# A change to a kernel

A Trainium2 kernel in raw Bass for eight cores. Each change is traced through the code before it is run; then its result is given, and at the end why.

## The inputs

From the reference program:

~~~python
kernel_name = 'mk_macaron_d1_jaxref_1024_7c04f3'
~~~

The reference program's inputs, by name, type and shape, before any split over the cores:

~~~text
L0_attn_x: float32 [16, 2048, 1024]
L0_attn_Wq: float32 [1024, 1024]
L0_attn_Wk: float32 [1024, 1024]
L0_attn_Wv: float32 [1024, 1024]
L0_attn_Wproj: float32 [1024, 1024]
L0_attn_lq1: float32 [64]
L0_attn_lk1: float32 [64]
L0_attn_lq2: float32 [64]
L0_attn_lk2: float32 [64]
L0_ffn_Wq: float32 [1024, 1024]
L0_ffn_bq: float32 [1024]
L0_ffn_Wk: float32 [1024, 1024]
L0_ffn_bk: float32 [1024]
L0_ffn_Wv: float32 [1024, 1024]
L0_ffn_bv: float32 [1024]
L0_ffn_Wr: float32 [1024, 16]
L0_ffn_br: float32 [16]
L0_ffn_Wo: float32 [256, 1024]
L0_ffn_bo: float32 [1024]
~~~

## The kernel

This version passes the check below. Parts that the changes do not touch are left out, as marked.

~~~python
import itertools
import math
import numpy as np
import ml_dtypes
import concourse.bass as bass
import concourse.mybir as mybir
from concourse.bass_utils import run_bass_kernel_spmd
F32 = mybir.dt.float32
BF16 = mybir.dt.bfloat16
U32 = mybir.dt.uint32
AF = mybir.ActivationFunctionType
ALU = mybir.AluOpType
AX = mybir.AxisListType
S = 2048
D = 1024
NT = 16
NC = 8
NB = 2
HD = 64
NH = 8
FK = 4
# ... lines 22 to 27 left out
def _rope_tables():
    dim = HD
    inv_freq = 1.0 / 10000.0 ** (np.arange(0, dim, 2, dtype=np.float32) / dim)
    t = np.arange(S, dtype=np.float32)
    freqs = np.outer(t, inv_freq)
    return np.cos(freqs).astype(np.float32), np.sin(freqs).astype(np.float32)
def _consts():
# ... lines 35 to 43 left out
    c["router"] = np.concatenate([
        (h[:, None] < h[None, :]).astype(np.float32), np.eye(16, dtype=np.float32),
        np.tile(np.arange(FK, dtype=np.float32)[None, :], (16, 1)), np.ones((16, 128), np.float32),
# ... lines 47 to 52 left out
        self.at = None
    def on(self, sem):
        self.count[sem.name] = self.count.get(sem.name, 0) + 1
        self.at = (sem, self.count[sem.name])
        return sem, 1
class Mem:
    def __init__(self, nc):
        self.x_io = nc.dram_tensor("x", [NB * S, D], F32, kind="ExternalInput").ap()
        self.y_io = nc.dram_tensor("y", [NB * S, D], F32, kind="ExternalOutput").ap()
# ... lines 62 to 73 left out
        self.qhat_d = nc.dram_tensor("qhat_d", [S, D], BF16, kind="Internal").ap()
        self.khat_d = nc.dram_tensor("khat_d", [S, D], BF16, kind="Internal").ap()
        self.vhat_d = nc.dram_tensor("vhat_d", [S, NH * 129], BF16, kind="Internal").ap()
        sbuf = lambda n, s, d: nc.alloc_sbuf_tensor(n, list(s), d).ap()
        self.x_res = sbuf("x_res", [128, NT * D], F32)
        self.reg_a = sbuf("reg_a", [128, NC * S], BF16)
# ... lines 80 to 82 left out
        self.vstrips = sbuf("vstrips", [128, 4160], BF16)
# ... lines 84 to 89 left out
        self.pt = sbuf("pt", [128, 2048], BF16)
        self.zstrip = sbuf("zstrip", [128, NT * 256], BF16)
# ... lines 92 to 105 left out
        ps = nc.alloc_psum_tensor("ps", [128, 4096], F32).ap()
        self.pb = [ps[:, i * 512:(i + 1) * 512] for i in range(8)]
        self.pwide = [ps[:, i * 1024:(i + 1) * 1024] for i in range(4)]
        self.psc = self.pwide[1:4]
# ... lines 110 to 115 left out
        self.ones16 = self.c32[:, 16:32]
        st = self.stats
        self.ln_mr, self.ln_lv, self.ln_r = (st[:, c0:c0 + 16] for c0 in (104, 120, 288))
# ... lines 119 to 122 left out
        vs = self.vstrips.bitcast(F32)
        self.acc = (self.scr2, vs[:, 0:1024])
# ... lines 125 to 129 left out
        (self.r_l1, self.r_l2, self.r_l, self.r_nmx, self.r_gt, self.r_eq, self.r_rank, self.r_sel, self.r_z, self.r_rz,
         self.r_ec, self.r_ds, self.r_ge, self.r_rg, self.r_gate, self.r_nws) = (col(488 + i) for i in range(16))
        self.r_hot, self.r_hotg = col(504, 4), col(508, 4)
        self.r_junk, self.r_junk2, self.r_diag, self.r_row = (col(512 + 16 * i, 16) for i in range(4))
        self.r_l1b, self.r_l12 = col(293), col(294)
        zf = self.zstrip.bitcast(F32)
        self.r_wrT = (self.scr[0:16, :], vs[0:16, 1024:2048])
        self.r_prod = zf[0:16, 0:1024]
        self.bo_row = (self.reg_a.bitcast(F32)[0:1, 4096:5120], self.big_b.bitcast(F32)[0:1, 0:1024])
# ... lines 139 to 146 stand in the diff
        self.ln_slots = (self.vprod2[:, 0:D], self.vprod[:, 0:D])
        self.ln_first_slots = [self.qk_strm[:, i * D:(i + 1) * D] for i in range(8)]
        scr12 = self.scr12.bitcast(BF16)
        self.p_ffn = ([scr12[:, i * 1024:(i + 1) * 1024] for i in range(4)] + [self.pt[:, 0:1024], self.pt[:, 1024:2048]],
                      [self.reg_a[:, i * 1024:(i + 1) * 1024] for i in range(6)])
        self.q_turned = [self.qk_strm[:, i * 1024:(i + 1) * 1024] for i in range(4)] + [
            self.wo[:, i * 1024:(i + 1) * 1024] for i in range(2)]
        self.mean_tmp = [self.wo.bitcast(F32)[:, i * 256:(i + 1) * 256] for i in range(2)]
        self.z_tiles = [self.zstrip[:, i * 1024:(i + 1) * 1024] for i in range(4)]
# ... lines 156 to 161 left out
        self.x_early = [ra[:, c0:c0 + D] for c0 in (3072, 5120, 6144, 7168)]
        a = nc.alloc_semaphore
        self.d_setup = a("d_setup")
        self.d_rope = a("d_rope")
        self.d_x = [a(f"d_x{i}") for i in range(NT)]
        self.d_early = [a(f"d_early{i}") for i in range(NT - EARLY_FROM)]
        self.d_y = [a(f"d_y{i}") for i in range(NT)]
        self.d_ln = [a(f"d_ln{i}") for i in range(2)]
        self.d_first = [a(f"d_first{i}") for i in range(8)]
# ... lines 171 to 177 stand in the diff
        self.d_qk = [a(f"d_qk{i}") for i in range(4)]
        self.d_v = [a(f"d_v{i}") for i in range(2)]
        self.d_qT = [a(f"d_qT{i}") for i in range(6)]
        self.d_vl = [a(f"d_vl{i}") for i in range(4)]
        self.d_zT = [a(f"d_zT{i}") for i in range(2)]
        self.d_wp = a("d_wp")
        self.dve = a("dve")
        self.act = a("act")
        self.pool = a("pool")
# ... lines 187 to 191 left out
        for n in ("diag", "row", "nmx", "soft", "hot", "idx", "rows", "ds", "ge", "sum", "hotg", "hotb", "cols", "gb",
# ... lines 193 to 196 left out
        self.fs, self.fe, self.fa, self.ff, self.fo, self.fr = a("fs"), a("fe"), a("fa"), a("ff"), a("fo"), a("fr")
# ... lines 198 to 205 left out
    def pair_weights(self, w, hp):
        c0 = (2 * w + hp) * S
        return self.reg_a[:, c0:c0 + 1024]
    def values(self, kt):
        return self.big_b[:, kt * V_COLS:kt * V_COLS + NH * 129]
    def ln2_turned(self, tt):
        if tt >= 9:
            return self.reg_a.rearrange("p (c t) -> p c t", c=NC)[:, :, tt * 128:(tt + 1) * 128]
        at = self.pt[:, (tt - 7) * 1024:(tt - 6) * 1024] if tt >= 7 else self.values(NT - 1 - tt)[:, 0:1024]
        return at.rearrange("p (c t) -> p c t", c=NC)
    def ln_input(self, L, i):
        tt = ln_tile(L, i)
        return self.x_early[tt - EARLY_FROM] if L == 3 and tt >= EARLY_FROM else self.x_tile(tt)
# ... lines 219 to 226 stand in the diff
    (NH - 1, p, side) for side in range(2) for p in range(NH)]
CORE_BLOCKS = [(i, kt) for i, (d, p, side) in enumerate(CORE_TILES) for kt in range(QT_PAIRS[d][side] + 1)]
CORE_GROUPS = len(CORE_BLOCKS) // GROUP
PAIR_GROUPS = CORE_GROUPS // NH
VALUE_LOADS = [(0, 0), (0, 3), (0, 7), (1, 12)]
QUARTERS = 4 * NT
OUT_LAG = 12
LAST = 16 * (NH - 1)
LAST_QUARTERS = dict(zip((0, 2, 4, 5, 6, 7, 8, 9, 10, 11, 12, 13), range(8 * (NH - 1) - OUT_LAG, QUARTERS - 8)))
MEANS_BESIDE = 12
LAST_PIECES = {s: [j] for j, s in enumerate((1, 3, 5, 7, 8, 11, 12, 13, 14), 8 * (NH - 3) - 5)}
# ... lines 238 to 245 left out
    d, p, side = CORE_TILES[i]
# ... lines 247 to 253 left out
    d, p, side = CORE_TILES[i]
# ... lines 255 to 258 left out
def tiles_from(n):
    return [i for i, kt in group_blocks(CORE_BLOCKS, n) if kt == 0] if n >= 0 else []
def group_blocks(blocks, n):
    return blocks[n * GROUP:(n + 1) * GROUP]
CORE_RING = [("scores", 0), ("scores", 1), ("scores", 2)]
for _n in range(0, CORE_GROUPS, 2):
    CORE_RING += [("scores", _m) for _m in (_n + 3, _n + 4) if _m < CORE_GROUPS]
    CORE_RING += [("out", quarter_before(_i)) for _m in (_n - 1, _n) for _i in tiles_from(_m)
                  if quarter_before(_i) is not None]
CORE_RING += [("out", quarter_before(_i)) for _i in tiles_from(CORE_GROUPS - 1) if quarter_before(_i) is not None]
LATE_QUARTERS = range(sum(kind == "out" for kind, _ in CORE_RING), QUARTERS)
CORE_RING += [("out", _e) for _e in LATE_QUARTERS]
CORE_AT = {e: i for i, e in enumerate(CORE_RING)}
# ... lines 272 to 279 stand in the diff
NEXT_ORDER = list(range(EARLY_FROM, NT)) + list(range(EARLY_FROM))
ONES = [(i, i + 1) for i in range(NT)]
TWOS = [(i, i + 2) for i in range(0, NT, 2)]
LN_GROUPS = [g for b in range(NB) for g in (TWOS[:7] + ONES[14:] if b else ONES, TWOS, TWOS[:7] + ONES[14:])]
def rstd_count(L, tt):
    return sum(len(g) for g in LN_GROUPS[:L]) + sum(lo <= tt for lo, hi in LN_GROUPS[L])
# ... lines 286 to 292 stand in the diff
    return k.ln_slots[i % 2] if L else k.ln_first_slots[i % 8]
def ln_landed(k, L, i):
    return (k.d_ln[i % 2], 16 * (8 * (L - 1) + i // 2 + 1)) if L else (k.d_first[i % 8], 16 * (i // 8 + 1))
def ln_tile(L, i):
    if L % 3 == 2:
        return QT_ORDER[i]
    return NEXT_ORDER[i] if L == 3 else i
def pe_program(t, k):
    for b in range(NB):
# ... lines 302 to 307 left out
def pe_means(t, k, R, lo, hi):
    L = 3 * (R // 2) + 2
    for o in range(lo, hi):
        t.wait_ge(k.s_rstd, rstd_count(L, o))
        rstd = k.ln_r[:, o:o + 1].broadcast_to([128, 16])
        for half in range(2):
            i = t.matmul(k.pb[half][0:16, 0:512], rstd, k.x_tile(QT_ORDER[o])[:, half * 512:(half + 1) * 512],
                         start=False, stop=(o == NT - 1))
            if o == NT - 1:
                i.then_inc((k.s_half, k.s_mean)[half], 1)
def pe_router(t, k, R):
    r = k.route
    small = k.pb[5]
    one16, one128 = k.r_one[:, 0:16], k.r_one
    if R == 0:
        for tt in range(NT):
            t.wait_ge(k.s_rstd, tt + 1)
            rstd = k.ln_r[:, tt:tt + 1].broadcast_to([128, 16])
            for half in range(2):
                i = t.matmul(k.pb[6 + half][0:16, 0:512], rstd, k.x_tile(tt)[:, half * 512:(half + 1) * 512],
                             start=(tt == 0), stop=(tt == NT - 1))
        i.then_inc(k.s_mean, 1)
# ... lines 330 to 336 stand in the diff
    t.matmul(small[0:16, 0:1], k.ones16, k.mr_col, start=True, stop=True).then_inc(k.s_mean, 1)
    t.matmul(small[0:16, 16:32], one16, k.r_diag, start=True, stop=True)._wait_ge(r["diag"], R + 1).then_inc(r["row"], 1)
    t.matmul(k.pb[4][:, 0:4], k.r_h128, k.r_hot, start=True, stop=True)._wait_ge(r["hot"], R + 1).then_inc(r["idx"], 1)
    t.matmul(small[0:16, 32:33], one16, k.r_ge, start=True, stop=True)._wait_ge(r["ge"], R + 1).then_inc(r["sum"], 1)
    cols = k.pb[6]
    for i in range(3):
        t.matmul(cols[:, 4 + 4 * i:8 + 4 * i], k.r_bias[i], k.r_hot, start=True, stop=True)
    t.matmul(cols[:, 0:4], one128, k.r_hotg, start=True, stop=True)._wait_ge(r["hotg"], R + 1).then_inc(r["cols"], 1)
LN2_RUNS = [[(0, 4)], [(4, 7), (7, 8)], [(8, 9), (9, 12)], [(12, 16)]]
def ln2_run(k, ch, lo, hi):
    if hi - lo == 1:
        return k.ln2_turned(lo)[:, ch, :]
    if lo >= 9:
        return k.reg_a[:, ch * S + lo * 128:ch * S + hi * 128]
    return k.big_b.rearrange("p (t c) -> p t c", t=NT)[:, NT - hi:NT - lo, ch * 128:(ch + 1) * 128][:, ::-1, :]
def pe_ffn_qkv(t, k, f, L):
    second = f % 2
    for u, (w, hp, qb) in enumerate(itertools.product(range(2), range(2), range(4))):
        if qb == 0:
            t.wait_ge(k.wpair, 4 * f + 2 * w + hp + 1)
        if w == 0 and hp == 0 and L:
# ... lines 358 to 364 left out
        if u == 4:
            t.wait_ge(k.d_wo, 16 * (f + 1))
            t.wait_ge(k.route["gbv"], f + 1)
            for half in range(2):
                for h in range(2):
                    i = t.matmul(k.pb[6 + half][0:1, 0:512], k.gbv[:, h:h + 1],
                                 k.wo[:, h * 1024 + half * 512:h * 1024 + (half + 1) * 512],
                                 start=(h == 0), stop=(h == 1))
            i.then_inc(k.route["crow"], 1)
        if u == 6:
            t.wait_ge(k.route["crow_ev"], f + 1)
            for half in range(2):
                i = t.matmul(k.pb[6 + half], k.ones_row_f32, k.bo_row[second][:, half * 512:(half + 1) * 512],
                             start=True, stop=True)
            i.then_inc(k.route["bias"], 1)
        for ch in range(NC):
            wp = k.pair_weights(w, hp)[:, ch * 128:(ch + 1) * 128]
            if second:
                for lo, hi in LN2_RUNS[qb]:
                    i = t.matmul(k.pb[u % 4][:, (lo - 4 * qb) * 128:(hi - 4 * qb) * 128], wp, ln2_run(k, ch, lo, hi),
                                 start=(ch == 0 and lo == 4 * qb), stop=(ch == NC - 1 and hi == 4 * qb + 4))
            else:
                i = t.matmul(k.pb[u % 4], wp, k.big_b[:, ch * S + qb * 512:ch * S + (qb + 1) * 512],
                             start=(ch == 0), stop=(ch == NC - 1))
# ... lines 389 to 392 left out
    for tt in range(NT):
# ... lines 394 to 397 left out
        for ch in range(NC):
            normed = k.ln2_turned(tt)[:, ch, :] if second else k.big_b[:, ch * S + tt * 128:ch * S + (tt + 1) * 128]
            i = t.matmul(k.pb[tt % 4][:, 0:256], normed,
                         wv[:, :, ch * 64:(ch + 1) * 64], start=(ch == 0), stop=(ch == NC - 1))
        i.then_inc(k.fv, 1)
    t.wait_ge(k.fv_ev, 16 * (f + 1))
    t.wait_ge(k.vinit, f + 1)
def ffn_released(t, k, f, at):
    if at < 2:
        return
    if at == 2:
        t.wait_ge(k.xb, 16 * (f + 1))
        return
    kind, n = FFN_RING[at - 3]
# ... lines 412 to 453 stand in the diff
        for m in (n + 3, n + 4):
            if m < FFN_GROUPS:
                scores(m)
# ... lines 457 to 471 stand in the diff
    for i in range(2):
        t.wait_ge(k.d_aw[i], 128 * (b + 1))
    t.wait_ge(k.wv, 8 * (b + 1))
    def project(tt, wb, bank):
        for fc in range(NC):
            for half in range(2):
                i = t.matmul(bank[:, half * 512:(half + 1) * 512], k.reg_a[:, fc * S + tt * 128:fc * S + (tt + 1) * 128],
                             wb[:, fc * D + half * 512:fc * D + (half + 1) * 512],
                             start=(fc == 0), stop=(fc == NC - 1))
        return i
    weights = (k.big_b[:, 0:NC * D], k.big_b[:, NC * D:2 * NC * D], k.wselg)
    for u in range(3 * NT):
        tt, w = u // 3, u % 3
        if w == 0:
            t.wait_ge(*ln_landed(k, L, tt))
# ... lines 487 to 494 stand in the diff
            t.wait_ge(k.fr, 16 * f + 16)
        if u >= 4:
            before, kind = (u - 4) // 3, (u - 4) % 3
            if kind == 2:
                t.wait_ge(k.av_ev, 16 * b + before + 1)
            else:
                t.wait_ge(k.ap_sq, 32 * b + 2 * before + kind + 1)
        project(tt, weights[w], k.pwide[u % 4]).then_inc(k.av if w == 2 else k.ap, 1)
# ... lines 503 to 519 left out
def pe_attn_core(t, k, b):
    n0 = CORE_GROUPS * b
    def scores(n):
        pw = core_buffer(k, "scores", n)
        core_released(t, k, b, CORE_AT["scores", n])
        for j, (m, kt) in enumerate(group_blocks(CORE_BLOCKS, n)):
            d, p, side = CORE_TILES[m]
            slot = q_slot(d, side)
            if kt == 0 and p == 0:
# ... lines 529 to 532 left out
            for hi in range(2):
                i = t.matmul(pw[:, hi * 512 + j * 128:hi * 512 + (j + 1) * 128],
                             k.reg_a[hi * 64:(hi + 1) * 64, p * S + kt * 128:p * S + (kt + 1) * 128],
                             k.q_turned[slot][hi * 64:(hi + 1) * 64, p * 128:(p + 1) * 128],
                             start=True, stop=True, tile_position=(hi * 64, 0))
        i.then_inc(k.cs, 1)
    def attend(n):
        t.wait_ge(k.ce, n0 + n + 1)
        for j, (m, kt) in enumerate(group_blocks(CORE_BLOCKS, n)):
            d, p, side = CORE_TILES[m]
            last = kt == QT_PAIRS[d][side]
            if kt == 0:
# ... lines 545 to 549 left out
            if p == 0 and side == 0 and (d, kt) in VALUE_LOADS:
                t.wait_ge(k.d_vl[VALUE_LOADS.index((d, kt))], 16 * (b + 1))
            if last:
                t.wait_ge(k.cm, 128 * b + m + 1)
            for hi in range(2):
                c0 = hi * 512 + j * 128
                i = t.matmul(k.pb[m % 2][:, hi * 129:(hi + 1) * 129], k.p_core[n % 6][:, c0:c0 + 128],
                             k.values(kt)[:, p * 129:(p + 1) * 129],
                             start=(kt == 0 and hi == 0), stop=(last and hi == 1))
# ... lines 559 to 570 left out
    for e in LATE_QUARTERS:
        if e == QUARTERS - 4:
            t.wait_ge(k.cf, 128 * (b + 1))
            t.wait_ge(k.s_beside, 4 * MEANS_BESIDE * (b + 1))
            for half in range(2):
                t.matmul(k.pb[half][0:16, 0:512], k.ones16, k.acc[1][:, half * 512:(half + 1) * 512],
# ... lines 577 to 581 left out
def act_setup(s, k):
    w, cst = k.wts, k.cst
    for dst, src in [
        (k.tri_bf, cst["tri_bf"][:, :]), (k.sm[:, 0:292], cst["router"][:, :]), (k.pcol, cst["pcol"][:, :]),
        (k.r_br, w["ffn_br"][:, :]),
        (k.r_bias[0].rearrange("p (a d) -> p a d", a=2), w["ffn_bq"][:, None, :].broadcast_to([16, 2, FDH])),
        (k.r_bias[1].rearrange("p (a d) -> p a d", a=2), w["ffn_bk"][:, None, :].broadcast_to([16, 2, FDH])),
        (k.r_bias[2].rearrange("p (a d) -> p a d", a=2), w["ffn_bv"][:, None, :].broadcast_to([16, 2, FDH])),
        (k.rows[:, 0:64], w["lq1"][None, :].broadcast_to([128, 64])),
        (k.rows[:, 64:128], w["lk1"][None, :].broadcast_to([128, 64])),
        (k.rows[:, 128:192], w["lq2"][None, :].broadcast_to([128, 64])),
        (k.rows[:, 192:256], w["lk2"][None, :].broadcast_to([128, 64])),
# ... lines 594 to 597 left out
def act_program(s, k):
    c = Order()
    act_setup(s, k)
    for b in range(NB):
# ... lines 602 to 618 left out
def act_rstd_log(s, k, c, L, group):
    lo, hi = group
    s.activation(out=k.ln_lv[:, lo:hi], in_=k.ln_var[:, lo:hi], func=AF.Ln, bias=k.lneps_col)._wait_ge(
        k.s_var, 16 * L + hi).then_inc(*c.on(k.s_log))
def act_rstd_exp(s, k, c, L, group):
    lo, hi = group
    s.activation(out=k.ln_r[:, lo:hi], in_=k.ln_lv[:, lo:hi], func=AF.Exp, scale=-0.5)._wait_ge(
# ... lines 626 to 635 left out
def act_ffn_weights(s, k, c, f):
    for w, hp in itertools.product(range(2), range(2)):
        c0 = (4 * w + 2 * hp) * 512
        s.copy(k.pair_weights(w, hp).rearrange("p (c s d) -> p s c d", c=NC, s=2),
               k.wsel[:, c0:c0 + 1024].rearrange("p (s c d) -> p s c d", s=2, c=NC))._wait_ge(
                   k.d_sel[2 * w + hp], 32 * (f + 1)).then_inc(*c.on(k.wpair))
def act_ffn_values(s, k, c, f):
    for tt in range(NT):
        s.copy(k.vstrips.rearrange("p (h t c) -> p h t c", h=FK, t=NT)[:, :, tt, 0:64],
               k.pb[tt % 4][:, 0:256].rearrange("p (h c) -> p h c", h=FK))._wait_ge(
                   k.fv, 16 * f + tt + 1).then_inc(*c.on(k.fv_ev))
def act_ffn_attn(s, k, c, f):
# ... lines 648 to 654 stand in the diff
            k.fs, FFN_GROUPS * f + n + 1).then_inc(*c.on(k.fe))
        if n in log_at:
            act_rstd_log(s, k, c, L, log_at[n])
        if n - 2 in log_at:
            act_rstd_exp(s, k, c, L, log_at[n - 2])
    for n in sorted(log_at):
        if n >= FFN_GROUPS:
            act_rstd(s, k, c, L, log_at[n])
    for lo, hi in groups:
        if hi - lo == 1 and (lo, hi) not in log_at.values():
            act_rstd(s, k, c, L, (lo, hi))
def qkv_f32(k, tt, w):
    c0 = (tt % 2) * 2048 + w * 1024
    return k.qk_strm.bitcast(F32)[:, c0:c0 + 1024]
def act_attn_qkv(s, k, c, b):
    sq = (k.scr, k.scr2)
    for tt in range(NT):
        for w in range(2):
            n = 32 * b + 2 * tt + w
            pw = k.pwide[(3 * tt + w) % 4]
            if n >= 4:
                s.wait_ge(k.ap_norm, n - 3)
            s.copy(qkv_f32(k, tt, w), pw)._wait_ge(k.ap, n + 1).then_inc(*c.on(k.ap_copy))
            if n >= 2:
                s.wait_ge(k.ap_ms, n - 1)
            s.activation(out=sq[w][:, 0:D], in_=pw, func=AF.Square).then_inc(*c.on(k.ap_sq))
# ... lines 681 to 689 left out
        s.copy(k.v_rows[tt % 2].rearrange("p (h c) -> p h c", h=NH)[:, :, 0:128],
               k.pwide[(3 * tt + 2) % 4].rearrange("p (h c) -> p h c", h=NH))._wait_ge(k.av, n + 1).then_inc(*c.on(k.av_ev))
# ... lines 692 to 701 left out
def act_attn_core(s, k, c, b):
    st = k.stats
    L = 3 * b + 2
    def rstd(d, side):
        cols = lambda a: moments_of(a, d, side)
        if 8 * b + d:
            s.wait_ge(k.c_norm, 2 * (8 * b + d))
        s.activation(out=cols(st[:, 136:152]), in_=cols(k.zmom[:, 208:224]), func=AF.Ln, bias=k.lneps_col,
                     scale=1.0 / 128)._wait_ge(k.cz_var, moments_count(b, d, side)).then_inc(*c.on(k.act))
        s.activation(out=cols(st[:, 224:240]), in_=cols(st[:, 136:152]), func=AF.Exp, scale=-0.5,
# ... lines 712 to 717 left out
        d, at = n // PAIR_GROUPS, n % PAIR_GROUPS
# ... lines 719 to 730 left out
def dve_program(v, k):
    c = Order()
    dve_setup(v, k, c)
    for b in range(NB):
# ... lines 735 to 745 left out
def dve_setup(v, k, c):
    for ap, val in [
        (k.ones_row_f32, 1.0), (k.ones16, 1.0), (k.lneps_col, LN_EPS), (k.rmseps_col, RMS_EPS),
# ... lines 749 to 751 left out
def dve_lambda(v, k, c):
    R = k.rows
# ... lines 754 to 758 left out
    v.tensor_scalar(k.neglam_col, R[:, 260:261], LAMBDA_INIT, -1.0, ALU.add, ALU.mult)._wait_ge(
# ... lines 760 to 770 left out
def dve_ln_apply(v, k, c, L, tt):
# ... lines 772 to 777 left out
    v.tensor_scalar(ln_slot(k, L, tt), k.ln_input(L, tt), k.ln_mu[:, one], k.ln_r[:, one],
                    ALU.subtract, ALU.mult)._wait_ge(k.s_rstd, rstd_count(L, tt)).then_inc(*c.on(k.s_out))
def dve_mean(v, k, c, R, tt):
    x, r, acc = k.ln_input(3 * (R // 2), tt), k.ln_r[:, tt:tt + 1], k.acc[R % 2]
    if tt == 0:
        v.tensor_scalar(acc, x, r, None, ALU.mult).then_inc(k.s_acc, 1)
    else:
        v.wait_ge(k.s_acc, tt)
        v.scalar_tensor_tensor(acc, x, r, acc, ALU.mult, ALU.add).then_inc(k.s_acc, 1)
def dve_router(v, k, c, R):
    r = k.route
    small = k.pb[5]
    wrT = k.r_wrT[R % 2]
    L = 3 * (R // 2) + 2 * (R % 2)
    v.wait_ge(k.s_rstd, rstd_count(L, NT - 1))
    if R == 0:
        v.wait_ge(k.d_setup, SETUP_LOADS * 16)
        v.reduce_sum(k.r_l12, wrT, axis=AX.X)._wait_ge(k.d_wr, 16).then_inc(*c.on(k.dve))
        v.tensor_scalar(k.r_nws, k.r_l12, -1.0 / S, None, ALU.mult)._wait_ge(*c.at).then_inc(*c.on(k.dve))
    v.scalar_tensor_tensor(k.ln_mr, k.ln_r, 1.0, k.ln_mu, ALU.mult, ALU.mult, accum_out=k.mr_col).then_inc(*c.on(k.s_mr))
# ... lines 798 to 804 stand in the diff
        v.wait_ge(k.s_mean, 2 * R + 1)
    v.scalar_tensor_tensor(k.r_prod[:, 0:512], mean[0:16, 0:512], 1.0 / S, wrT[:, 0:512], ALU.mult, ALU.mult,
                           accum_out=k.r_l1).then_inc(*c.on(k.dve))
    v.wait_ge(k.s_mean, 2 * R + 1)
    v.scalar_tensor_tensor(k.r_prod[:, 512:1024], mean[0:16, 512:1024], 1.0 / S, wrT[:, 512:1024], ALU.mult, ALU.mult,
                           accum_out=k.r_l1b).then_inc(*c.on(k.dve))
    prods = c.at
    v.wait_ge(k.s_mean, 2 * R + 2)
    v.scalar_tensor_tensor(k.r_l2, k.pb[5][0:16, 0:1], k.r_nws, k.r_br, ALU.mult, ALU.add).then_inc(*c.on(k.dve))
    v.tensor_add(k.r_l12, k.r_l1, k.r_l1b)._wait_ge(*prods).then_inc(*c.on(k.dve))
    v.tensor_add(k.r_l, k.r_l12, k.r_l2)._wait_ge(*c.at).then_inc(*c.on(k.dve))
    v.tensor_scalar(k.r_diag, k.r_id, k.r_l, None, ALU.mult)._wait_ge(*c.at).then_inc(*c.on(r["diag"]))
# ... lines 817 to 819 left out
    v.scalar_tensor_tensor(k.r_junk2, row, k.r_l, k.r_one[:, 0:16], ALU.is_gt, ALU.mult,
                           accum_out=k.r_gt).then_inc(*c.on(k.dve))
    v.scalar_tensor_tensor(k.r_diag, row, k.r_l, k.r_lt, ALU.is_equal, ALU.mult, accum_out=k.r_eq).then_inc(*c.on(k.dve))
    v.tensor_add(k.r_rank, k.r_gt, k.r_eq)._wait_ge(*c.at).then_inc(*c.on(k.dve))
    v.tensor_scalar(k.r_hot, k.r_ranks, k.r_rank, None, ALU.is_equal)._wait_ge(*c.at).then_inc(*c.on(r["hot"]))
    v.tensor_scalar(k.r_sel, k.r_rank, float(FK), None, ALU.is_lt).then_inc(*c.on(k.dve))
    v.reciprocal(k.r_rz, k.r_z)._wait_ge(r["soft"], R + 1).then_inc(*c.on(k.dve))
    v.wait_ge(*c.at)
    v.scalar_tensor_tensor(k.r_ds, k.r_ec, k.r_rz, k.r_sel, ALU.mult, ALU.mult).then_inc(*c.on(r["ds"]))
    v.tensor_scalar(k.sel_rows, k.pb[4][:, 0:4], k.pcol, None, ALU.add)._wait_ge(r["idx"], R + 1).then_inc(*c.on(r["rows"]))
# ... lines 830 to 832 left out
    v.tensor_scalar(k.r_hotg, k.r_hot, k.r_gate, None, ALU.mult).then_inc(*c.on(r["hotg"]))
    v.wait_ge(r["cols"], R + 1)
    v.tensor_copy(k.gate_row, k.pb[6][:, 0:4]).then_inc(*c.on(k.dve))
    for s in range(2):
        part = slice(64 * s, 64 * s + 64)
        picked = k.pb[6][part, 0:16].rearrange("p (a h s) -> p a h s", h=2, s=2)[:, :, :, s]
        v.tensor_copy(k.cols8[part].rearrange("p (a h) -> p a h", h=2), picked).then_inc(*c.on(r["gb"] if s else k.dve))
    v.tensor_mul(k.gbv, k.bias_col[:, 4:6], k.gate_col)._wait_ge(*c.at).then_inc(*c.on(r["gbv"]))
def dve_ffn_qkv(v, k, c, f):
    def add_bias(i):
# ... lines 843 to 846 left out
        v.scalar_tensor_tensor(k.x_tile(i), k.pwide[3], 0.5, k.x_tile(i), ALU.mult, ALU.add).then_inc(*c.on(k.xb))
    v.memset(k.vstrips.rearrange("p (a c) -> p a c", c=65)[:, :, 64:65], 1.0).then_inc(*c.on(k.vinit))
    for u, (w, hp, qb) in enumerate(itertools.product(range(2), range(2), range(4))):
        v.tensor_scalar((k.qsel, k.ksel)[w][:, hp * S + qb * 512:hp * S + (qb + 1) * 512], k.pb[u % 4],
                        k.bias_col[:, 2 * w + hp:2 * w + hp + 1], k.gate_col[:, hp:hp + 1],
                        ALU.add, ALU.mult)._wait_ge(k.fq, 16 * f + u + 1).then_inc(*c.on(k.fq_ev))
        if u == 3:
            v.wait_ge(k.d_bo, 16 * (f + 1))
            v.tensor_tensor(k.bo_row[f % 2], k.pwide[3][0:1, :], k.bo_row[f % 2], ALU.add)._wait_ge(
# ... lines 856 to 858 left out
    for i in range(9, NT):
        add_bias(i)
    if f == 0:
        dve_lambda(v, k, c)
def dve_ffn_attn(v, k, c, f):
    b, ci = f // 2, f % 2
    def fixup(i):
        m = 16 * f + i
# ... lines 867 to 878 stand in the diff
            k.fo, 16 * f + i + 1).then_inc(*c.on(k.fr))
    def norm_after(i):
        L = 3 * b + 1
        v.wait_ge(k.fr, 16 * f + i + 1)
        dve_ln_stats(v, k, c, L, i)
        if i >= 2:
            dve_ln_apply(v, k, c, L, i - 2)
    def stats_next_batch(j):
        tt = NEXT_ORDER[j]
        if tt >= EARLY_FROM:
            v.wait_ge(k.d_early[tt - EARLY_FROM], 16)
        else:
            v.wait_ge(k.d_x[tt], 16 * (b + 2))
        dve_ln_stats(v, k, c, 3 * b + 3, j)
    def norm_next_batch(j):
        dve_ln_apply(v, k, c, 3 * b + 3, j)
        dve_mean(v, k, c, 2 * b + 2, j)
    def centre_values(ch):
        strip = k.wv_strip.rearrange("p (h d) -> p h d", h=NH)
        v.reduce_sum(k.wv_mean, strip, axis=AX.X)._wait_ge(k.d_wv, 16 * (8 * b + ch + 1)).then_inc(*c.on(k.dve))
        v.tensor_scalar(k.wv_mean, k.wv_mean, -1.0 / 128, None, ALU.mult)._wait_ge(*c.at).then_inc(*c.on(k.dve))
        v.tensor_tensor(k.wselg[:, ch * D:(ch + 1) * D].rearrange("p (h d) -> p h d", h=NH), strip,
                        k.wv_mean[:, :, None].broadcast_to([128, NH, 128]), ALU.add)._wait_ge(*c.at).then_inc(*c.on(k.wv))
# ... lines 902 to 926 stand in the diff
    dve_ffn_qkv(v, k, c, f)
    dve_ffn_attn(v, k, c, f)
def dve_attn_qkv(v, k, c, b):
    st = k.stats
    v.wait_ge(k.d_rope, 32)
    temps = [k.vstrips[:, i * 1024:(i + 1) * 1024] for i in range(4)] + [k.pt[:, 0:1024], k.pt[:, 1024:2048]]
    heads = lambda a: a.rearrange("p (h d) -> p h d", d=64)
    halves = lambda a: a.rearrange("p (h e d) -> p h e d", e=2, d=32)
    wide = [128, 16, 2, 32]
    for tt in range(NT):
# ... lines 937 to 946 left out
        for w in range(2):
            v.tensor_tensor(heads(temps[w]), heads(qkv_f32(k, tt, w)),
                            k.qkrstd[:, 16 * w:16 * w + 16][:, :, None].broadcast_to([128, 16, 64]),
                            ALU.mult)._wait_ge(k.ap_copy, n + w + 1).then_inc(*c.on(k.ap_norm))
# ... lines 951 to 957 left out
        cosb = k.cosb_bf[:, tt * 32:(tt + 1) * 32][:, None, None, :].broadcast_to(wide)
        sinb = k.sinb_bf[:, tt * 32:(tt + 1) * 32][:, None, None, :].broadcast_to(wide)
        for w in range(2):
            v.tensor_tensor(halves(temps[2 + w]), halves(temps[w]), cosb, ALU.mult)._wait_ge(
                k.ap_norm, n + w + 1).then_inc(*c.on(k.ap_cos))
            v.tensor_tensor(halves(temps[4 + w]), halves(temps[w])[:, :, ::-1, :], sinb, ALU.mult).then_inc(*c.on(k.ap_sin))
        for w in range(2):
# ... lines 965 to 968 left out
            out = halves(k.zstrip[:, slot * 1024:(slot + 1) * 1024])
# ... lines 970 to 973 left out
def dve_attn_core(v, k, c, b):
    st, zm = k.stats, k.zmom
    L, R = 3 * b + 2, 2 * b + 1
    def z_head(i):
        d, p, side = CORE_TILES[i]
        return k.z_tiles[2 * (d % 2) + side][:, p * 128:(p + 1) * 128]
    def fixup(i):
        m = 128 * b + i
        d, p, side = CORE_TILES[i]
        ob, rd, o2 = k.pb[i % 2], k.zst[:, 2 * (i % 2):2 * (i % 2) + 2], k.zst[:, 4 + 128 * (i % 2):132 + 128 * (i % 2)]
        v.reciprocal(rd, ob[:, 0:258].rearrange("p (a c) -> p a c", c=129)[:, :, 128:129])._wait_ge(
# ... lines 985 to 987 left out
        v.tensor_scalar(o2, ob[:, 129:257], rd[:, 1:2], k.neglam_col, ALU.mult, ALU.mult)._wait_ge(k.c_rec, m + 1).then_inc(*c.on(k.c_t1))
# ... lines 989 to 993 left out
        v.scalar_tensor_tensor(z_head(i), ob[:, 0:128], rd[:, 0:1], o2, ALU.mult, ALU.add)._wait_ge(
            k.c_t1, m + 1).then_inc(*c.on(k.cf))
    def statistics(i):
        d, p, side = CORE_TILES[i]
        m0 = 96 * (d % 2) + 6 * (2 * p + side)
        v.bn_stats(zm[:, m0:m0 + 6], z_head(i))._wait_ge(k.cf, 128 * b + i + 1).then_inc(*c.on(k.c_bn))
    def moments(d, side):
# ... lines 1001 to 1010 left out
        v.tensor_tensor(sq, dif, dif, ALU.mult)._wait_ge(*c.at).then_inc(*c.on(k.dve))
        v.scalar_tensor_tensor(var, sq, 32.0, var, ALU.mult, ALU.add)._wait_ge(*c.at).then_inc(*c.on(k.cz_var))
    def normalise(d, side):
# ... lines 1014 to 1016 left out
        v.tensor_tensor(z, z, rs[:, :, None].broadcast_to([128, NH, 128]), ALU.mult).then_inc(*c.on(k.c_norm))
# ... lines 1018 to 1062 left out
    for i, (d, p, side) in enumerate(CORE_TILES):
        if d == NH - 1:
            between_last(i - LAST)
        elif side == 0:
# ... lines 1067 to 1083 left out
def pool_program(g, k):
    c = Order()
    xv = k.x_io.rearrange("(b t p) f -> b t p f", b=NB, p=128)
    for tt in range(NT):
# ... lines 1088 to 1092 left out
    for b in range(NB):
# ... lines 1094 to 1096 left out
        if b + 1 < NB:
            pool_early(g, k, b)
        pool_exchange(g, k, b)
def pool_exchange(g, k, b):
    yv = k.y_io.rearrange("(b t p) f -> b t p f", b=NB, p=128)
    xv = k.x_io.rearrange("(b t p) f -> b t p f", b=NB, p=128)
    for tt in range(NT):
        g.dma_start(out=yv[b, tt], in_=k.x_tile(tt))._wait_ge(
            k.fr, 16 * (2 * b + 1) + tt + 1).then_inc(k.d_y[tt], 16)
        if b + 1 < NB and tt < EARLY_FROM:
            g.wait_ge(k.d_y[tt], 16 * (b + 1))
            g.dma_start(out=k.x_tile(tt), in_=xv[b + 1, tt]).then_inc(k.d_x[tt], 16)
def pool_early(g, k, b):
    xv = k.x_io.rearrange("(b t p) f -> b t p f", b=NB, p=128)
    g.wait_ge(k.fv, 16 * (2 * b + 2))
    for tt in range(EARLY_FROM, NT):
        g.dma_start(out=k.x_early[tt - EARLY_FROM], in_=xv[b + 1, tt]).then_inc(k.d_early[tt - EARLY_FROM], 16)
def pool_late(g, k, b):
    xv = k.x_io.rearrange("(b t p) f -> b t p f", b=NB, p=128)
    for tt in range(EARLY_FROM, NT):
# ... lines 1117 to 1121 left out
def pool_ffn(g, k, b, ci):
    f = 2 * b + ci
    w = k.wts
    slot = [k.big_b[:, i * NC * D:(i + 1) * NC * D] for i in range(2)]
    def load_wo():
        if f:
            g.wait_ge(k.fo, 16 * f)
        if ci:
# ... lines 1130 to 1135 left out
    for i, name in enumerate(("ffn_wq", "ffn_wk", "ffn_wv")):
        if f == 2 and i == 2:
            load_wo()
        for h in range(FK):
            g.indirect_dma_start(out=k.wsel[:, (4 * i + h) * 512:(4 * i + h + 1) * 512], out_offset=None, in_=w[name][:, :],
                                 in_offset=bass.IndirectOffsetOnAxis(ap=k.sel_rows[:, h:h + 1], axis=0)).then_inc(
                                     k.d_sel[2 * i + h // 2], 16)
    if ci == 0 and b:
        pool_late(g, k, b)
    if ci == 0:
        strips = [(c, name) for c in range(NC) for name in ("attn_wqT", "attn_wkT", "attn_wvT")]
# ... lines 1147 to 1153 stand in the diff
            else:
                if ch:
                    g.wait_ge(k.wv, 8 * b + ch)
                g.dma_start(out=k.wv_strip, in_=src).then_inc(k.d_wv, 16)
def pool_mean(g, k, c, b, j):
    o, quarter = j // 4, j % 4
    n = 4 * MEANS_BESIDE * b + j
    cols = slice(quarter * 256, (quarter + 1) * 256)
    x, r, acc = k.x_tile(QT_ORDER[o])[:, cols], k.ln_r[:, o:o + 1], k.acc[1][:, cols]
    g.wait_ge(k.s_rstd, rstd_count(3 * b + 2, o))
    if o == 0:
        if quarter == 0:
            g.wait_ge(k.ap_rope, 32 * (b + 1))
        g.tensor_scalar(acc, x, r, None, ALU.mult).then_inc(k.s_beside, 1)
    else:
        tmp = k.mean_tmp[j % 2]
        g.wait_ge(k.s_beside, n - 1)
        g.tensor_scalar(tmp, x, r, None, ALU.mult).then_inc(*c.on(k.pool))
        g.tensor_tensor(acc, acc, tmp, ALU.add)._wait_ge(*c.at).then_inc(k.s_beside, 1)
def pool_attn(g, k, c, b):
    vt = k.vhat_d.rearrange("(t p) c -> p t c", p=128)
    def load_values(i, lo, hi):
        for j in range(2):
            g.wait_ge(k.d_v[j], 16 * (8 * b + (hi + 1 - j) // 2))
        g.dma_start(out=k.big_b.rearrange("p (t c) -> p t c", c=V_COLS)[:, lo:hi, 0:NH * 129], in_=vt[:, lo:hi, :]).then_inc(
# ... lines 1179 to 1184 left out
    for n in range(CORE_GROUPS):
# ... lines 1186 to 1189 left out
        for j, (i, kt) in enumerate(group_blocks(CORE_BLOCKS, n)):
            d, p, side = CORE_TILES[i]
            if kt == QT_PAIRS[d][side]:
                pt = k.p_core[n % 6].rearrange("p (a q) -> p a q", a=2)[:, :, j * 128:(j + 1) * 128]
                g.tensor_tensor(pt, pt, k.tri_bf[:, None, :].broadcast_to([128, 2, 128]), ALU.mult)._wait_ge(
# ... lines 1195 to 1197 left out
def sp_program(q, k):
    for tt in range(NT):
        turn_normed(q, k, 0, tt)
    for b in range(NB):
# ... lines 1202 to 1204 left out
        if b + 1 < NB:
            load_router_weights(q, k, 0)
        sp_ffn_second(q, k, b)
    for tt in range(NT):
        q.wait_ge(k.d_y[tt], 16 * NB)
def load_router_weights(q, k, second):
    q.dma_start(out=k.r_wrT[second], in_=k.wts["ffn_wrT"][:, :]).then_inc(k.d_wr, 16)
def load_ffn_bias(q, k, second):
    q.dma_start(out=k.bo_row[second], in_=k.wts["ffn_bo"][None, :]).then_inc(k.d_bo, 16)
def turn_normed(q, k, L, tt):
    if L % 3 == 2:
        out = k.ln2_turned(ln_tile(L, tt))
    else:
        strips = (k.reg_a if L % 3 == 1 else k.big_b[:, 0:NC * S]).rearrange("p (c t) -> p c t", c=NC)
        out = strips[:, :, tt * 128:(tt + 1) * 128]
# ... lines 1220 to 1245 stand in the diff
        q.wait_ge(k.d_qk[2 * (qt % 2)], 16 * (8 * b + qt // 2 + 1))
        q.dma_start_transpose(k.q_turned[slot].rearrange("p (c t) -> p c t", c=NC),
                              k.qhat_d[qt * 128:(qt + 1) * 128, :]).then_inc(k.d_qT[slot], 16)
    def turn_z(d, side):
        if d:
            q.wait_ge(k.ao, QUARTERS * b + 4 * (2 * d - 2 + side) + 4)
        elif b:
            q.wait_ge(k.ao, QUARTERS * b)
        q.dma_start_transpose(k.z_turned[side].rearrange("p (c t) -> p c t", c=NC),
                              k.z_tiles[2 * (d % 2) + side])._wait_ge(
                                  k.c_norm, 2 * (8 * b + d) + side + 1).then_inc(k.d_zT[side], 16)
    for tt in range(NT):
        slot = (2 * tt) % 4
        q.dma_start(out=k.qhat_d.rearrange("(t p) f -> t p f", p=128)[tt],
                    in_=k.zstrip[:, slot * 1024:(slot + 1) * 1024])._wait_ge(
                        k.ap_rope, 32 * b + 2 * tt + 1).then_inc(k.d_qk[slot], 16)
        q.wait_ge(k.av, 16 * b + tt + 1)
        q.dma_start_transpose(k.reg_a.rearrange("p (c t) -> p c t", c=NC)[:, :, tt * 128:(tt + 1) * 128],
                              k.zstrip[:, (slot + 1) * 1024:(slot + 2) * 1024])._wait_ge(
# ... lines 1265 to 1267 left out
        if tt == 11:
            q.wait_ge(k.fo, 16 * (2 * b + 1))
# ... lines 1270 to 1275 left out
    for d in range(1, NH + 1):
# ... lines 1277 to 1280 left out
        turn_z(d - 1, 0)
        turn_z(d - 1, 1)
        if d >= 2:
            for o in (2 * d - 4, 2 * d - 3):
                turn_normed(q, k, 3 * b + 2, o)
    for o in (NT - 2, NT - 1):
        turn_normed(q, k, 3 * b + 2, o)
# ... lines 1288 to 1310 left out
def make_inputs(inputs, core):
    x = np.ascontiguousarray(np.asarray(inputs["L0_attn_x"])[2 * core:2 * core + 2].reshape(NB * S, D))
# ... lines 1313 to 1336 left out
def kernel(**inputs):
# ... lines 1338 to 1342 left out
    out = np.stack([r["y"].reshape(NB, S, D) for r in res.results])
    return out.reshape(16, S, D).astype(np.float32)
~~~

## The check

Each version is built for the chip and then run in the instruction-level simulator with its race detector on. The run must end, and the outputs must be finite and agree with the reference within bounds. A version can fail by a data race, a semaphore race, a deadlock, NaN or inf, wrong values, a read of memory that it has not written, or a refusal by the build. The simulator fills memory that was never written with NaN and refuses most reads of bytes that still belong to an earlier tile. The race detector takes semaphore waits and drains, with what follows from them, as order. Queue order serves between TensorE's matmuls and transposes, except in the row-tile case below; on another engine it does not order a compute instruction's write after an earlier compute instruction's read, whatever the distance. It also counts as data races, when nothing orders them, two engines on one PSUM bank and 32-partition quadrant, reads included; two matmuls from different row tiles of one tiling mode into one bank and quadrant; and two Pool instructions in which different Q7 cores both read or both write the same 16 partitions, the cores being counted from each operand's start partition. A wait on an engine's compute instruction covers its earlier compute instructions. Most reads of SBUF or PSUM bytes last written under another tensor's name are refused, padding included.

## Change 1, to the kernel above

~~~diff
--- before.py
+++ after.py
@@ -139,8 +139,9 @@
         self.cols8, self.gate_row = self.rowbuf[:, 0:8], self.rowbuf[:, 8:12]
         self.gate_col, self.bias_col = self.cols8[:, 0:2], self.cols8[:, 2:8]
         self.wsel = self.wselg[:, 0:6144]
-        self.z_ring = [self.zstrip[:, i * 256:(i + 1) * 256] for i in range(3)]
-        self.zt_ring = [self.zstrip[:, 768 + i * 256:1024 + i * 256] for i in range(3)]
+        self.z_ring = [self.zstrip[:, i * 256:(i + 1) * 256] for i in range(4)]
+        self.z_pairs = [self.zstrip[:, i * 512:(i + 1) * 512] for i in range(2)]
+        self.zt_ring = [self.zstrip[:, 1024 + i * 256:1280 + i * 256] for i in range(4)]
         self.qsel = self.qk_strm[:, 0:4096]
         self.ksel = self.qk_strm[:, 4096:8192]
         self.v_rows = (self.vprod, self.vprod2)
@@ -171,7 +172,7 @@
         self.d_wr = a("d_wr")
         self.d_bo = a("d_bo")
         self.d_sel = [a(f"d_sel{i}") for i in range(6)]
-        self.d_zf = [a(f"d_zf{i}") for i in range(3)]
+        self.d_zf = [a(f"d_zf{i}") for i in range(4)]
         self.d_wo = a("d_wo")
         self.d_aw = [a(f"d_aw{i}") for i in range(2)]
         self.d_wv = a("d_wv")
@@ -219,8 +220,10 @@
     def x_tile(self, tt):
         return self.x_res[:, tt * D:(tt + 1) * D]
 GROUP = 4
-FFN_BLOCKS = [(hp, qt, kt) for qt in range(NT) for hp in range(2) for kt in range(NT)]
-FFN_GROUPS = len(FFN_BLOCKS) // GROUP
+FFN_UNITS = [(two, hp) for two in range(NT // 2) for hp in range(2)]
+UNIT_GROUPS = NT // 2
+FFN_GROUPS = len(FFN_UNITS) * UNIT_GROUPS
+FFN_OUT_LAG = 22
 QT_PAIRS = [(7, 8)] + [(15 - i, i) for i in range(7)]
 QT_ORDER = [qt for two in QT_PAIRS for qt in two]
 CORE_TILES = [(d, p, side) for d in range(NH - 1) for p in range(NH) for side in range(2)] + [
@@ -272,8 +275,8 @@
 FFN_RING = [("scores", 0), ("scores", 1), ("scores", 2)]
 for _n in range(0, FFN_GROUPS, 2):
     FFN_RING += [("scores", _m) for _m in (_n + 3, _n + 4) if _m < FFN_GROUPS]
-    if _n % 8 == 2 and _n > 16:
-        FFN_RING.append(("out", _n // 8 - 2))
+    if _n % 8 == FFN_OUT_LAG % 8 and _n >= FFN_OUT_LAG:
+        FFN_RING.append(("out", (_n - FFN_OUT_LAG) // 8))
 FFN_RING += [("out", NT - 2), ("out", NT - 1)]
 FFN_AT = {e: i for i, e in enumerate(FFN_RING)}
 EARLY_FROM = 12
@@ -286,7 +289,7 @@
 def ffn_buffer(k, kind, n):
     return k.psc[FFN_AT[kind, n] % 3]
 def z_uses(f, i):
-    return (6, 5, 5)[i % 3] * f + i // 3 + 1
+    return 4 * f + i // 4 + 1
 def core_buffer(k, kind, n):
     return k.psc[CORE_AT[kind, n] % 3]
 def ln_slot(k, L, i):
@@ -330,7 +333,7 @@
     elif R % 2 == 0:
         t.wait_ge(k.s_acc, 16)
         for half in range(2):
-            i = t.matmul(k.pb[6 + half][0:16, 0:512], k.ones16, k.acc[R % 2][:, half * 512:(half + 1) * 512],
+            i = t.matmul(k.pb[half][0:16, 0:512], k.ones16, k.acc[R % 2][:, half * 512:(half + 1) * 512],
                          start=True, stop=True)
         i.then_inc(k.s_mean, 1)
     t.wait_ge(k.s_mr, R + 1)
@@ -412,42 +415,41 @@
     t.wait_ge(*((k.fe, FFN_GROUPS * f + n + 1) if kind == "scores" else (k.fr, 16 * f + n + 1)))
 def pe_ffn_out(t, k, f, i):
     ffn_released(t, k, f, FFN_AT["out", i])
-    t.wait_ge(k.d_zf[i % 3], 16 * z_uses(f, i))
+    t.wait_ge(k.d_zf[i % 4], 16 * z_uses(f, i))
     ob = ffn_buffer(k, "out", i)
     for half in range(2):
         cols = slice(half * 512, (half + 1) * 512)
         for ch in range(2):
-            m = t.matmul(ob[:, cols], k.zt_ring[i % 3][:, ch * 128:(ch + 1) * 128],
+            m = t.matmul(ob[:, cols], k.zt_ring[i % 4][:, ch * 128:(ch + 1) * 128],
                          k.wo[:, ch * 1024 + half * 512:ch * 1024 + (half + 1) * 512], start=(ch == 0), stop=(ch == 1))
     m.then_inc(k.fo, 1)
 def pe_ffn_attn(t, k, f):
     n0 = FFN_GROUPS * f
     def scores(n):
-        blocks = group_blocks(FFN_BLOCKS, n)
+        (two, hp), kt0 = FFN_UNITS[n // UNIT_GROUPS], 2 * (n % UNIT_GROUPS)
         pw = ffn_buffer(k, "scores", n)
         ffn_released(t, k, f, FFN_AT["scores", n])
-        for j, hi in itertools.product(range(GROUP), range(2)):
-            hp, qt, kt = blocks[j]
-            i = t.matmul(pw[:, hi * 512 + j * 128:hi * 512 + (j + 1) * 128],
-                         k.ksel[hi * 64:(hi + 1) * 64, hp * S + kt * 128:hp * S + (kt + 1) * 128],
-                         k.qsel[hi * 64:(hi + 1) * 64, hp * S + qt * 128:hp * S + (qt + 1) * 128],
+        for j, hi in itertools.product(range(2), range(2)):
+            i = t.matmul(pw[:, hi * 512 + j * 256:hi * 512 + (j + 1) * 256],
+                         k.ksel[hi * 64:(hi + 1) * 64, hp * S + (kt0 + j) * 128:hp * S + (kt0 + j + 1) * 128],
+                         k.qsel[hi * 64:(hi + 1) * 64, hp * S + two * 256:hp * S + (two + 1) * 256],
                          start=True, stop=True, tile_position=(hi * 64, 0))
         i.then_inc(k.fs, 1)
     def attend(n):
         t.wait_ge(k.fe, n0 + n + 1)
         pt = k.p_ffn[f % 2][n % 6]
-        for j, (hp, qt, kt) in enumerate(group_blocks(FFN_BLOCKS, n)):
-            m = 16 * f + qt
-            if kt == 0 and hp == 0 and m >= 2:
-                t.wait_ge(k.ff, m - 1)
-            for hi in range(2):
-                c0 = hi * 512 + j * 128
-                h = 2 * hp + hi
-                i = t.matmul(k.pb[qt % 2][:, h * 65:(h + 1) * 65], pt[:, c0:c0 + 128],
-                             k.vstrips[:, h * 1040 + kt * 65:h * 1040 + (kt + 1) * 65],
-                             start=(kt == 0 and h == 0), stop=(kt == NT - 1 and h == FK - 1))
-            if kt == NT - 1 and hp == 1:
-                i.then_inc(k.fa, 1)
+        u, kt0 = n // UNIT_GROUPS, 2 * (n % UNIT_GROUPS)
+        hp, m = FFN_UNITS[u][1], 16 * f + u
+        if kt0 == 0 and m >= 2:
+            t.wait_ge(k.ff, m - 1)
+        for j, side, hi in itertools.product(range(2), range(2), range(2)):
+            kt, h = kt0 + j, 2 * hp + hi
+            c0 = hi * 512 + j * 256 + side * 128
+            i = t.matmul(k.pb[u % 2][:, (2 * side + hi) * 65:(2 * side + hi + 1) * 65], pt[:, c0:c0 + 128],
+                         k.vstrips[:, h * 1040 + kt * 65:h * 1040 + (kt + 1) * 65],
+                         start=(kt == 0 and side == 0 and hi == 0), stop=(kt == NT - 1 and side == 1 and hi == 1))
+        if kt == NT - 1:
+            i.then_inc(k.fa, 1)
     for n in range(3):
         scores(n)
     for n in range(0, FFN_GROUPS, 2):
@@ -457,15 +459,15 @@
         for m in (n - 1, n):
             if m >= 0:
                 attend(m)
-        if n % 8 == 2 and n > 16:
-            pe_ffn_out(t, k, f, n // 8 - 2)
+        if n % 8 == FFN_OUT_LAG % 8 and n >= FFN_OUT_LAG:
+            pe_ffn_out(t, k, f, (n - FFN_OUT_LAG) // 8)
     attend(FFN_GROUPS - 1)
-    pe_ffn_out(t, k, f, NT - 2)
 def pe_ffn(t, k, b, ci):
     f = 2 * b + ci
     pe_ffn_qkv(t, k, f, 3 * b + 2 * ci)
     pe_ffn_attn(t, k, f)
     if ci:
+        pe_ffn_out(t, k, f, NT - 2)
         pe_ffn_out(t, k, f, NT - 1)
 def pe_attn_qkv(t, k, b):
     f, L = 2 * b, 3 * b + 1
@@ -487,8 +489,9 @@
         if u == 0:
             t.wait_ge(k.ff, 16 * (f + 1))
         elif u == 1:
+            pe_ffn_out(t, k, f, NT - 2)
             pe_ffn_out(t, k, f, NT - 1)
-            t.wait_ge(k.fe, FFN_GROUPS * (f + 1))
+            t.wait_ge(k.fr, 16 * f + 14)
         elif u == 2:
             t.wait_ge(k.fr, 16 * f + 15)
         elif u == 3:
@@ -648,7 +651,7 @@
     b, ci = f // 2, f % 2
     L = 3 * b + 1 + 2 * ci
     groups = LN_GROUPS[L] if L < 3 * NB else []
-    first = 8 * 1 + 4 if ci else 8 * 3 + 2
+    first = 8 * 2 + 2 if ci else 8 * 4
     log_at = {8 * (hi - 1) + first: (lo, hi) for lo, hi in groups if hi < NT and (ci or hi - lo == 2)}
     for n in range(FFN_GROUPS):
         s.activation(out=k.p_ffn[ci][n % 6], in_=ffn_buffer(k, "scores", n), func=AF.Exp, scale=0.125)._wait_ge(
@@ -798,7 +801,7 @@
     v.wait_ge(k.d_wr, 16 * (R + 1))
     if R:
         v.wait_ge(r["gb"], R)
-    mean = k.pwide[0 if R % 2 else 3]
+    mean = k.pwide[0 if R else 3]
     if R % 2:
         v.wait_ge(k.s_half, R // 2 + 1)
     else:
@@ -867,12 +870,18 @@
         ob = k.pb[i % 2][:, 0:260].rearrange("p (a c) -> p a c", c=65)
         rd = k.stats[:, 160 + 8 * (i % 2):168 + 8 * (i % 2)]
         v.reciprocal(rd[:, 0:4], ob[:, :, 64:65])._wait_ge(k.fa, m + 1).then_inc(*c.on(k.dve))
-        v.tensor_mul(rd[:, 4:8], rd[:, 0:4], k.gate_row)._wait_ge(*c.at).then_inc(*c.on(k.dve))
-        if z_uses(f, i) > 1:
-            v.wait_ge(k.d_zf[i % 3], 16 * (z_uses(f, i) - 1))
-        v.tensor_tensor(k.z_ring[i % 3].rearrange("p (a d) -> p a d", d=64), ob[:, :, 0:64],
-                        rd[:, 4:8][:, :, None].broadcast_to([128, 4, 64]), ALU.mult)._wait_ge(
-                            *c.at).then_inc(*c.on(k.ff))
+        two, hp = FFN_UNITS[i]
+        v.tensor_tensor(rd[:, 4:8].rearrange("p (t h) -> p t h", t=2), rd[:, 0:4].rearrange("p (t h) -> p t h", t=2),
+                        k.gate_row[:, None, 2 * hp:2 * hp + 2].broadcast_to([128, 2, 2]), ALU.mult)._wait_ge(
+                            *c.at).then_inc(*c.on(k.dve))
+        gated = c.at
+        if hp == 0 and z_uses(f, 2 * two) > 1:
+            for tt in (2 * two, 2 * two + 1):
+                v.wait_ge(k.d_zf[tt % 4], 16 * (z_uses(f, tt) - 1))
+        out = k.z_pairs[two % 2].rearrange("p (t e) -> p t e", t=2)[:, :, hp * 128:(hp + 1) * 128]
+        v.tensor_tensor(out.rearrange("p t (h d) -> p t h d", d=64), ob[:, :, 0:64].rearrange("p (t h) d -> p t h d", t=2),
+                        rd[:, 4:8].rearrange("p (t h) -> p t h", t=2)[:, :, :, None].broadcast_to([128, 2, 2, 64]),
+                        ALU.mult)._wait_ge(*gated).then_inc(*c.on(k.ff))
     def add_output(i):
         x = k.x_tile(i)
         v.scalar_tensor_tensor(x, ffn_buffer(k, "out", i), 0.5, x, ALU.mult, ALU.add)._wait_ge(
@@ -902,25 +911,24 @@
     centre_at = {(3 * ch + 2) // 2 + 1: ch for ch in range(NC)} if ci == 0 else {}
     for i in range(NT):
         fixup(i)
-        if i >= 1:
-            add_output(i - 1)
-        if ci == 0 and i >= 1:
-            norm_after(i - 1)
+        if i >= 2:
+            add_output(i - 2)
+        if ci == 0 and i >= 2:
+            norm_after(i - 2)
         if i in centre_at:
             centre_values(centre_at[i])
         if ci and b + 1 < NB:
             if i >= 2:
                 norm_next_batch(i - 2)
-            for j in ([0, 1] if i == 0 else [i + 1]):
-                if j < NT:
-                    stats_next_batch(j)
+            for j in ([0, 1], [2], [3], [])[i] if i < 4 else [i]:
+                stats_next_batch(j)
     if ci and b + 1 < NB:
         norm_next_batch(NT - 2)
-    add_output(NT - 1)
-    if ci == 0:
-        norm_after(NT - 1)
-    elif b + 1 < NB:
         norm_next_batch(NT - 1)
+    for i in (NT - 2, NT - 1):
+        add_output(i)
+        if ci == 0:
+            norm_after(i)
 def dve_ffn(v, k, c, b, ci):
     f = 2 * b + ci
     dve_router(v, k, c, f)
@@ -1147,7 +1155,7 @@
         g.wait_ge(k.fv, 16 * (f + 1))
         for i, (ch, name) in enumerate(strips):
             if i % 2 == 0 and i:
-                g.wait_ge(k.d_zf[(i // 2 - 1) % 3], 16 * z_uses(f, i // 2 - 1))
+                g.wait_ge(k.ff, 16 * f + i // 2)
             src = w[name][ch * 128:(ch + 1) * 128, :]
             if i % 3 < 2:
                 g.dma_start(out=slot[i % 3][:, ch * D:(ch + 1) * D], in_=src).then_inc(k.d_aw[i % 3], 16)
@@ -1220,26 +1228,29 @@
     q.dma_start_transpose(out, ln_slot(k, L, tt))._wait_ge(
         k.s_out, 16 * L + tt + 1).then_inc(ln_landed(k, L, tt)[0], 16)
 def turn_z(q, k, f, i):
-    if i >= 3:
-        q.wait_ge(k.fo, 16 * f + i - 2)
-    q.dma_start_transpose(k.zt_ring[i % 3].rearrange("p (c t) -> p c t", c=2), k.z_ring[i % 3])._wait_ge(
-        k.ff, 16 * f + i + 1).then_inc(k.d_zf[i % 3], 16)
+    if i >= 4:
+        q.wait_ge(k.fo, 16 * f + i - 3)
+    q.dma_start_transpose(k.zt_ring[i % 4].rearrange("p (c t) -> p c t", c=2), k.z_ring[i % 4])._wait_ge(
+        k.ff, 16 * f + 2 * (i // 2) + 2).then_inc(k.d_zf[i % 4], 16)
 def sp_ffn_first(q, k, b):
-    for i in range(NT):
+    for i in range(0, NT, 2):
         turn_z(q, k, 2 * b, i)
-        if i >= 3:
-            turn_normed(q, k, 3 * b + 1, i - 3)
+        turn_z(q, k, 2 * b, i + 1)
+        for tt in (i - 3, i - 2):
+            if tt >= 0:
+                turn_normed(q, k, 3 * b + 1, tt)
     for tt in range(NT - 3, NT):
         turn_normed(q, k, 3 * b + 1, tt)
 def sp_ffn_second(q, k, b):
-    for i in range(NT):
+    for i in range(0, NT, 2):
         turn_z(q, k, 2 * b + 1, i)
-        if b + 1 < NB and i >= 3:
-            turn_normed(q, k, 3 * b + 3, i - 3)
+        turn_z(q, k, 2 * b + 1, i + 1)
+        for tt in (i - 1, i):
+            if b + 1 < NB and tt >= 0:
+                turn_normed(q, k, 3 * b + 3, tt)
     if b + 1 < NB:
         load_ffn_bias(q, k, 0)
-        for tt in range(NT - 3, NT):
-            turn_normed(q, k, 3 * b + 3, tt)
+        turn_normed(q, k, 3 * b + 3, NT - 1)
 def sp_attn(q, k, b):
     def turn_queries(d, side):
         slot, qt = q_slot(d, side), QT_PAIRS[d][side]
~~~

### Trace

1. Hunks in order.
- `z_ring` goes from 3 to 4 slots (zstrip 0:1024). `z_pairs` is two 512-column views of the same bytes. `zt_ring` is 4 slots at 1024:2048. There are four `d_zf`.
- `FFN_BLOCKS` becomes `FFN_UNITS` (tile pair, head pair), 16 units of 8 groups. `FFN_OUT_LAG` is 22 and the ring follows it; `z_uses` follows the four slots.
- `pe_router` for R=2 writes pb[0:2] instead of pb[6:8]; `dve_router` reads `pwide[0]` to match.
- PE scores use N=256, attend is per unit, and out 14 moves from the end of `pe_ffn_attn` to just before out 15.
- ACT `first` becomes 18 or 32. The DVE fixup writes pairs, `add_output` lags by 2, and next-batch statistics are rescheduled.
- Pool paces on `ff`. SP turns z in pairs.

2. Ring arithmetic. Outs appear at n = 22+8i, so n = 22..126 gives i = 0..13. With 14 and 15 appended that is 144 entries, matching 128 scores and 16 outs. scores(127) is at 140, out 13 at 141, out 14 at 142, out 15 at 143; modulo 3 the outs use pwide[1], pwide[2], pwide[3]. The PE loop issues in the same order, so every `FFN_RING[at - 3]` wait names the buffer's previous user.

3. Score and attend layout. Scores write `hi*512 + j*256`, 256 wide, so the two row tiles stay in separate banks. Attend reads `c0 = hi*512 + j*256 + side*128`, consistent with qsel columns `two*256`. The one `start` is at kt=0, side=0, hi=0. The Trainium skill states on its PSUM page that it clears the bits of the whole bank, so the other three column groups overwrite first and accumulate afterwards. The columns end at 260, and the last stop falls on side 1, hi 1.

4. Fixup layout. PSUM index `2*side + hi` is split `(t h)` in `ob`, `rd` and the output. `gate_row[:, None, 2*hp:2*hp+2]` selects heads 2hp+h. `z_pairs[two % 2]`, half t, is slot 2*(two%2)+t = (2two+t)%4, which is `z_ring[tt % 4]`. The output has three free dims, as the rope operands do. Values agree.

5. Are the `rd` and PSUM reuses ordered? reciprocal(i) overwrites `rd` read by fixup(i-2) on the same engine. It waits `fa` m+1, and PE waited `t.wait_ge(k.ff, m - 1)` before unit i, which means fixup(i-2) finished. That same wait protects pb[u%2].

6. z reuse. For two=2, fixup(4) waits d_zf[0] and d_zf[1] at use 1 (f=0), so transposes of tiles 0 and 1 have landed before their slots are rewritten. hp=1 follows in DVE order with the same slots already free. Across f, `z_uses(1,0)-1 = 4` is tile 12's use. turn_z(i) waits `ff` 2*(i//2)+2, both units of the pair, and `fo` i-3, so out(i-4) has read that zt slot. At i<4 of a later f, the `ff` wait covers DVE's earlier add_output(15), which waited `fo`. Each d_zf has one DMA outstanding, so no wait can be met by the wrong increment.

7. Could PE and DVE deadlock? add_output(i-2) follows fixup(i), which needs attend(8i+7). scores(8i+13) needs that add's `fr` and is issued at loop 8i+10, while attend(8i+7) was issued at loop 8i+8. out(i-2) is issued at 8i+6. Trial i=2: out 0 at loop 22, attend 23 at loop 24, scores 29 at loop 26. out(i) needs unit 2*(i//2)+1, at latest group 8i+15, before 8i+22.

8. ACT waits, ci=0. The log of group hi is at 8hi+24 and needs statistics(hi-1) at DVE step hi+1, whose fixup needs attend(8hi+15). apply(hi-4) at step hi needs the exp at 8hi+10, whose scores need only `fr` 16f+hi-2, from step hi-1. Numbers for hi=2: log 40, exp 42. hi=12 gives 120 and 122; hi=14 gives 136 and falls to the trailing `act_rstd`. The code serving (14,16) is left out.

9. ACT waits, ci=1. The log is at 8hi+10: hi=2 at 26, hi=4 at 42, hi=14 at 122. Statistics j run at steps 0,0,1,2,4,5..15, all sixteen once. statistics(hi-1) is ready no later than step hi-1, attend(8hi-1). norm_next(j) at step j+2 can need the exp at 8j+28, and add_output(j) has already run in that step, so scores are not held by it. Tile i-4's reload for statistics(i) follows add_output(i-4) at step i-2. Trailing rstds serve 14 and 15.

10. SP order. First FFN: after turn_z(i), turn_z(i+1), the normed tiles i-3 and i-2 are turned; s_out(i-2) comes at step i+2, before turn_z(i+2) needs step i+3. Tiles 0..12 in the loop plus 13..15 cover all. Second FFN: i-1 and i cover 0..14, then 15. s_out(i) also comes at step i+2. apply(15) plausibly needs slot 13 turned; that sits after turn_z(15), whose `fo` demand is only 12. No cycle.

11. Moved outs before attention. u=0 writes pwide[0] after `ff` 16(f+1). u=1 issues outs 14 and 15, then waits `fr` 16f+14, which frees pwide[1], out 13's buffer. u=2 waits `fr` +15 for pwide[2], u=3 +16 for pwide[3]. The removed `fe` wait is replaced by the ring: out 13's own release precedes it. DVE needs nothing from PE past u=1 for these adds.

12. Router R=2. PE waits `s_acc` 16, issued after fixups 14 and 15, so pb[0:2] are free. Outs 14 and 15 are still being added from pwide[2] and pwide[3], but PE touches pb[5] only after `s_mr`, which DVE issues after both adds; pb[4] and pb[6] come later still. DVE reads `pwide[0 if R else 3]`, matching the new banks. `r_prod` covers zstrip 0:2048, all of the rings; it is written after `s_mean`, when PE has passed every d_zf wait and out.

13. Pool pacing. The new wait is at most `ff` 16f+11. centre_values(ch) at step (3ch+2)//2+1 finds `ff` already ahead: ch=7 needs 11 at step 12. Overwriting big_b is guarded by `fv`, so the dropped d_zf wait protected no bytes there.

14. Weighing. No step leaves an unordered access, a cycle or a wrong index. The riskiest new access is PE's R=2 write into pb[0:2], closed by `t.wait_ge(k.s_acc, 16)`, with `s_mr` keeping pb[5] from the late adds. The residual risk lies in left-out lines (LN slot waits, the (14,16) rstd). The forecast is a pass.

Verdict before the run: it passes the check (chance of passing: 84 in 100).

### Result

The version passed the check. It also gave the right result on a Trainium2 chip.

## Why change 1 passed

A near version failed with a data race:

~~~text
PsumBankConflict: PSUM bank conflict (core 0): PE WRITE(ps) and the earlier DVE READ(ps) both use PSUM bank 6, partitions 0-31, and nothing orders them: the earlier instruction is DVE instruction #1375 and engine PE is only synchronized with DVE instructions through #1374.
[cut]
~~~

From that version to this one:

~~~diff
--- before.py
+++ after.py
@@ -334,5 +334,5 @@
         t.wait_ge(k.s_acc, 16)
         for half in range(2):
-            i = t.matmul(k.pb[6 + half][0:16, 0:512], k.ones16, k.acc[R % 2][:, half * 512:(half + 1) * 512],
+            i = t.matmul(k.pb[half][0:16, 0:512], k.ones16, k.acc[R % 2][:, half * 512:(half + 1) * 512],
                          start=True, stop=True)
         i.then_inc(k.s_mean, 1)
@@ -802,5 +802,5 @@
     if R:
         v.wait_ge(r["gb"], R)
-    mean = k.pwide[0 if R % 2 else 3]
+    mean = k.pwide[0 if R else 3]
     if R % 2:
         v.wait_ge(k.s_half, R // 2 + 1)
@@ -923,7 +923,8 @@
             for j in ([0, 1], [2], [3], [])[i] if i < 4 else [i]:
                 stats_next_batch(j)
+    if ci and b + 1 < NB:
+        norm_next_batch(NT - 2)
+        norm_next_batch(NT - 1)
     for i in (NT - 2, NT - 1):
-        if ci and b + 1 < NB:
-            norm_next_batch(i)
         add_output(i)
         if ci == 0:
~~~

The riskiest place is the end of the second FFN before the next batch's router. By the ring count out 15 is entry 143, so it sits in `pwide[3]`, banks 6 and 7; out 14 is in `pwide[2]`. DVE now issues `norm_next_batch(NT - 1)`, which completes `s_acc` 16, before `add_output(NT - 1)` reads `pwide[3]`. PE's R=2 mean matmul waits only for `s_acc` 16.

It holds because the matmul now writes `k.pb[half][0:16, 0:512]`. The last readers of those banks are fixups 14 and 15, which DVE issues before the last `s_acc` increment; a wait on an engine's compute instruction covers its earlier compute instructions. `mean = k.pwide[0 if R else 3]` reads the same banks. PE's later writes to banks 4 to 6 follow `t.wait_ge(k.s_mr, R + 1)`, which DVE raises after both adds.

The near version wrote `k.pb[6 + half]`, and its `norm_next_batch(i)` also stood before `add_output(i)`. Its message, PE writing bank 6 against a DVE read with PE synchronized through #1374, fits #1374 as the last `s_acc` step and #1375 as `add_output(15)` (likely). Reordering alone does not help: both orders put `s_acc` 16 before that read. The old kernel was safe at bank 6 because `add_output(NT - 1)` came before `norm_next_batch(NT - 1)`.

The message and the skill's PSUM page both give the rule: two engines on one bank and quadrant must be ordered.

The trace in hindsight. The forecast was right. Step 12 decided it: banks 0 and 1 are free at `s_acc` 16 while outs 14 and 15 may still be read from `pwide[2]` and `pwide[3]`, and `s_mr` keeps bank 5 away. The near message shows that very hazard. 

Step 8 left the rstd of group (14,16) to code that is not printed, and step 10 said "plausibly needs slot 13 turned" of an unseen wait; step 14 named both as residual risk. The simulator pass and the chip run show that neither broke the result.

To carry over. When a drain of a PSUM buffer is moved behind the increment that lets PE start its next phase, work out which bank that drain reads and check that PE's first writes after the wait go to banks whose last readers precede the increment.
